# A change to a kernel

A Trainium2 kernel in raw Bass. Each change is traced through the code before it is run; then its result is given, and at the end why.

## The inputs

From the reference program:

~~~python
kernel_name = 'mk_decoder_preln_d1_seqx_r4_586e8d'
~~~

The reference program's inputs, by name, type and shape:

~~~text
x: float32 [4, 512, 256]
ctx_1024: float32 [4, 512, 256]
mask_BxS2_bk1: bool [4, 512]
L0_attn_W_Q: float32 [16, 64, 256]
L0_attn_W_K: float32 [16, 64, 256]
L0_attn_W_V: float32 [16, 64, 256]
L0_attn_W_O: float32 [16, 256, 64]
L0_xattn_Wq: float32 [256, 256]
L0_xattn_bq: float32 [256]
L0_xattn_Wk: float32 [256, 256]
L0_xattn_bk: float32 [256]
L0_xattn_Wv: float32 [256, 256]
L0_xattn_bv: float32 [256]
L0_xattn_Wo: float32 [256, 256]
L0_xattn_bo: float32 [256]
L0_ffn_wqkv: float32 [2, 256, 1536]
L0_ffn_q_scale: float32 [2, 64]
L0_ffn_k_scale: float32 [2, 64]
L0_ffn_wo: float32 [2, 512, 256]
L0_ffn_ln_g: float32 [2, 256]
L0_ffn_ln_b: float32 [2, 256]
L0_ffn_w1: float32 [2, 256, 1364]
L0_ffn_b1: float32 [2, 1364]
L0_ffn_w2: float32 [2, 682, 256]
L0_ffn_b2: float32 [2, 256]
~~~

## The kernel

This version passes the check below. Parts that the changes do not touch are left out, as marked.

~~~python
from contextlib import ExitStack
import numpy as np
import concourse.bass as bass
from concourse import mybir
F32 = mybir.dt.float32
F32R = mybir.dt.float32r
U8 = mybir.dt.uint8
ALU = mybir.AluOpType
ACT = mybir.ActivationFunctionType
AX = mybir.AxisListType
P = 128
B, S, D = 4, 512, 256
T = S // P
# ... lines 14 to 18 left out
XH, XDH = 16, 16
DEPTH, FH, FDH = 2, 8, 64
INNER = FH * FDH
FPAIRS = FH // 2
HID = int(D * 4 * 2 / 3)
NF = 6
FT = -(-HID // NF)
# ... lines 26 to 28 left out
NEG = -1e30
LN_EPS = 1e-5
# ... lines 31 to 37 left out
LOC = 2 * P
# ... lines 39 to 43 left out
def constants():
    ident = np.eye(P, dtype=np.float32)
    i = np.arange(P)[:, None]
    j = np.arange(P)[None, :]
    causal = np.zeros((P, S), np.float32)
    causal[:, S - P:] = np.where(j <= i, 0.0, NEG)
    local = np.concatenate([np.where(i <= j, 0.0, NEG), np.where(j <= i, 0.0, NEG)], 1).astype(np.float32)
    heads = (i // XDH == j // XDH).astype(np.float32)
    half = np.arange(0, FDH, 2, dtype=np.float32)
    inv_freq = (1.0 / np.float32(10000.0) ** (half / np.float32(FDH))).astype(np.float32)
    t = np.arange(S, dtype=np.float32)
    freqs = t[:, None] * inv_freq[None, :]
    freqs = np.concatenate([freqs, freqs], -1)
    base = ((half + np.float32(0.4 * FDH)) / np.float32(1.4 * FDH)).astype(np.float32)
    power = ((t - S // 2) / np.float32(W // 2)).astype(np.float32)
    scale = (base[None, :] ** power[:, None]).astype(np.float32)
    scale = np.concatenate([scale, scale], -1)
    cos, sin = np.cos(freqs), np.sin(freqs)
# ... lines 62 to 71 stand in the diff
        def sem(name):
            return ctx.enter_context(nc.semaphore(name))
        def sbt(stack, name, shape, dt=F32):
            return stack.enter_context(nc.sbuf_tensor(name, shape, dt))
        psum = [ctx.enter_context(nc.psum_tensor(f"psum{i}", [P, 512], F32)) for i in range(8)]
        full = [sem(f"full{i}") for i in range(8)]
        read = [sem(f"read{i}") for i in range(8)]
        ident = sbt(ctx, "ident", [P, P])
        neg_half = sbt(ctx, "neg_half", [P, 16])
# ... lines 81 to 83 left out
        y = sbt(ctx, "y", [P, B, T, D])
# ... lines 85 to 92 left out
        stats = sbt(ctx, "stats", [P, 2, T, 12])
        mv = sbt(ctx, "mv", [P, 2, T, 2])
        rstd = sbt(ctx, "rstd", [P, 2, T])
# ... lines 96 to 110 left out
        heads = sbt(ab, "heads", [P, P])
# ... lines 112 to 125 left out
        causal = sbt(ab, "causal", [P, S])
# ... lines 127 to 143 left out
        kv = sbt(r1, "kv", [P, 2, T, 2 * D])
        xn = sbt(r1, "xn", [P, 2, T, D])
        kf = sbt(r1, "kf", [P, 2, T, D])
        ktmp = sbt(r1, "ktmp", [P, T, D])
# ... lines 148 to 153 left out
        w1_lo = sbt(ctx, "w1_lo", [P, E2, 2 * HID], F32R)
        w1_hi = sbt(ctx, "w1_hi", [P, E2, 2 * HID], F32R)
        w2 = sbt(ctx, "w2", [FT, NF, D])
        wo = sbt(ctx, "wo", [P, FPAIRS, D])
        lng = sbt(ctx, "lng", [P, DEPTH, E2])
# ... lines 159 to 165 stand in the diff
        hn = sbt(ctx, "hn", [P, T, D])
        wqk_next = sbt(ctx, "wqk_next", [P, 2, E2, INNER])
        hnT_hi = sbt(ctx, "hnT_hi", [P, E2, S], F32R)
        hnT_lo = sbt(ctx, "hnT_lo", [P, E2, S], F32R)
        raw = ExitStack()
        hnT = sbt(raw, "hnT", [P, E2, S])
# ... lines 172 to 175 left out
        local = sbt(ctx, "local", [P, LOC])
# ... lines 177 to 199 left out
        ld_causal = sem("ld_causal")
        ld_local, ld_const, ld_xw, ld_wo = sem("ld_local"), sem("ld_const"), sem("ld_xw"), sem("ld_wo")
        ld_ctx = [sem(f"ld_ctx{b}") for b in range(B)]
        ld_x = [sem(f"ld_x{b}") for b in range(B)]
        ld_aw = sem("ld_aw")
        x_hi, a_hi, a_lo = sem("x_hi"), sem("a_hi"), sem("a_lo")
        set0 = sem("set0")
        ln_stats, ln_mv = sem("ln_stats"), sem("ln_mv")
        ln_eps, ln_rstd = sem("ln_eps"), sem("ln_rstd")
        ln_done = sem("ln_done")
        q_hi, k_hi, k_both = sem("q_hi"), sem("k_hi"), sem("k_both")
        k_zero = sem("k_zero")
        s_neg, s_rden = sem("s_neg"), sem("s_rden")
        s_exp, s_prob = sem("s_exp"), sem("s_prob")
        k_keep, k_min, k_fin, k_ss, k_rec, k_done = (
            sem(n) for n in ("k_keep", "k_min", "k_fin", "k_ss", "k_rec", "k_done"))
        k_exp, k_sq, k_sqrt = sem("k_exp"), sem("k_sq"), sem("k_sqrt")
        q_relu, q_exp, q_sq = sem("q_relu"), sem("q_exp"), sem("q_sq")
        q_fin, q_max, kvs_done = sem("q_fin"), sem("q_max"), sem("kvs_done")
        q_rn, bo_done = sem("q_rn"), sem("bo_done")
        x2_st = sem("x2_st")
        ld_rot, ld_small, ld_wqkv, ld_lwo, ld_w1, ld_w2 = (
# ... lines 222 to 228 stand in the diff
        h_hi = sem("h_hi")
        l_tab, l_ss, l_ssm, l_neg, l_rden = (
# ... lines 231 to 237 stand in the diff
        passed_v, passed_p = sem("passed_v"), sem("passed_p")
        NU = PAIRS * B
        K_DMAS = 16 * 2 * 2
        def use_s(u, h, k):
            return k, 2 * u + h
# ... lines 243 to 256 left out
        plan = {}
        def take(key, bank):
            plan[key] = (bank, count[bank])
            count[bank] += 1
        STEPS = DEPTH * B
        SET1 = 2
        UNITS = STEPS * FPAIRS
# ... lines 264 to 270 stand in the diff
                    "q3@1 Tqk2@1 fb2 k3@1 tab@5 fa3 hid4@-1 Ta2 hid5@-1 weights@2 hT@2")
        STEP_ACT = ("Tqk0@1 v1@1 AV0 hnT@-1 q2@1 v2@1 Ta1 ea2 Tb1 k2@1 eb2 hid0@-1 hid1@-1 hid2@-1 "
                    "hid3@-1 Tqk1@1 q3@1 ea3 k3@1 Tqk2@1 AV1 hid4@-1 Ta2 hid5@-1 weights@2 hT@2 eb3 "
                    "Tqk3@1 q0@2 Tb2 v3@1 k0@2 Ta3 q1@2 AV2 ea0@1 Tb3 k1@2 wparts AV3 Ta0@1 eb0@1 ea1@1 "
# ... lines 275 to 281 stand in the diff
                name, _, lead = token.partition("@")
                n = m + int(lead or 0)
                what = name[:2] if name[:2] == "w2" else name.rstrip("012345")
                i = int(name[len(what):] or 0)
# ... lines 286 to 292 left out
                if what in ("ea", "eb", "fa", "fb", "Ta", "Tb"):
                    items.append(({"e": "exp", "f": "soft", "T": "T"}[what[0]], u, "ab".index(what[1])))
                if what in ("Tqk", "wo", "hid", "w2"):
# ... lines 296 to 305 left out
        cross = [("awo", 0), ("norm2", 0), ("kv", 0), ("keys", 0), ("awo", 1), ("x1T", 0), ("norm2", 1), ("kv", 1),
# ... lines 307 to 309 left out
                 ("KV", 3), ("x1T", 2), ("x1T", 3), ("weights", 0), ("hT", 0), ("xq", 2), ("qadd", 2), ("kvs", 2),
# ... lines 311 to 313 left out
                 ("qkv", 0, 2, "q"), ("qkv", 0, 2, "k"), ("Tqk", 0, 1), ("qkv", 0, 2, "v"), ("qkv", 0, 3, "q"),
                 ("qkv", 0, 3, "k"), ("Tqk", 0, 2), ("qkv", 0, 3, "v"), ("hT", 1), ("qkv", 1, 0, "q"),
                 ("Tqk", 0, 3), ("Sa", 0), ("qkv", 1, 0, "k"), ("Sb", 0), ("qkv", 1, 0, "v"), ("exp", 0, 0),
                 ("exp", 0, 1), ("soft", 0, 0), ("soft", 0, 1)]
# ... lines 318 to 324 stand in the diff
        def order_of(cycle):
            middle = [item for m in range(-2, STEPS + 2) for item in step_items(cycle, m) if item not in placed]
            return cross + middle + closing
        pe_order, dve_order, act_order, pool_order = (
# ... lines 329 to 331 left out
        def turn(key, which):
            take(key, banks[which][turns[which] % len(banks[which])])
            turns[which] += 1
        for what, *at in pe_order:
            if what == "awo":
                for tp in range(2):
                    turn(("awo", at[0], tp), "a")
            if what == "kv":
                for t in range(T):
                    turn(("kv", at[0], t), "c")
            if what == "KV":
                turn((what, *at), "x")
            if what in ("xq", "xo", "xw"):
                for e in range(2):
                    turn((what, at[0], e), "x")
            if what in ("x1T", "hT", "hnT"):
                for e in range(E2):
                    turn((what, at[0], e), "t")
            if what == "qkv":
                turn((at[2], at[0], at[1]), "g")
            if what == "wo" and at[0] < STEPS - 1 or what in ("wo_early", "w2"):
                turn((what.split("_")[0], *at), "g")
# ... lines 354 to 361 stand in the diff
            if what == "T":
                turn(("T", *at, 0), "t")
                turn(("T", *at, 1), "t")
            if what == "AV":
                turn(("O", at[0]), "g")
            if what in ("Sa", "Sb"):
                take(("S", at[0], 0, what), 0)
                take(("S", at[0], 1, what), 1)
        def wait_free(pe, use):
            bank, n = use
            if not (isinstance(n, int) and n == 0):
                pe.wait_ge(read[bank], n)
            return psum[bank]
        def wait_full(eng, use):
            bank, n = use
            eng.wait_ge(full[bank], n + 1)
            return psum[bank]
        def wait_read(eng, use):
            bank, n = use
            eng.wait_ge(read[bank], n + 1)
# ... lines 382 to 396 left out
        def _(sp):
# ... lines 398 to 402 left out
            sp.dma_start(ident[:, :], a["c_ident"]).then_inc(ld_const, 16)
            quad_weights(0)
            load_x(1)
            sp.dma_start(causal[:, :], a["c_causal"]).then_inc(ld_causal, 16)
# ... lines 407 to 415 left out
            sp.dma_start(heads[:, :], a["c_heads"]).then_inc(ld_xw, 16)
            def layer_w1(l):
                sp.dma_start(w1_raw[:, :, :], a["w1"][l].rearrange("(k p) c -> p k c", p=P)).then_inc(ld_w1, 16)
            def layer_wo(l):
                sp.dma_start(wo[:, :, :], a["wo"][l].rearrange("(k p) c -> p k c", p=P)).then_inc(ld_lwo, 16)
            def layer_w2(l):
                main = a["w2"][l, 0:FT * (NF - 1), :].rearrange("(k p) c -> p k c", p=FT)
                sp.dma_start(w2[:, 0:NF - 1, :], main).then_inc(ld_w2, 16)
                sp.dma_start(w2[0:FL, NF - 1, :], a["w2"][l, FT * (NF - 1):HID, :]).then_inc(ld_w2, 16)
# ... lines 425 to 449 left out
            sp.dma_start(local[:, :], a["c_local"]).then_inc(ld_local, 16)
# ... lines 451 to 460 left out
            layer_w1(0)
            layer_w2(0)
            for l in range(DEPTH):
                sp.dma_start(lng[:, l, :], a["ln_g"][l]).then_inc(ld_small, 16)
# ... lines 465 to 471 stand in the diff
            layer_wqkv(1, 0, wqk_next[:, 0])
            layer_wqkv(1, 1, wqk_next[:, 1])
            for e in range(E2):
                wait_full(sp, plan["hnT", B - 3, e])
            layer_wqkv(1, 2, wv_next[:, :, :])
            for tp in range(2):
                wait_read(sp, plan["wo", B - 1, tp])
# ... lines 479 to 481 left out
            for tp in range(2):
                wait_full(sp, plan["w2", B - 1, tp])
# ... lines 484 to 490 left out
            for b in range(B):
                dst = out[b].rearrange("(t p) e -> p t e", p=P)
                if b < B - 2:
                    sp.wait_ge(fin_done, b + 1)
                    sp.dma_start(dst, y[:, b, :, :]).then_inc(out_st, 16)
                else:
                    for tp in range(2):
                        wait_read(sp, plan["w2", STEPS - B + b, tp])
                        rows = slice(2 * tp, 2 * tp + 2)
                        sp.dma_start(dst[:, rows], y[:, b, rows, :]).then_inc(out_st, 16)
            sp.wait_ge(out_st, 16 * (B + 2))
        @block.gpsimd
        def _(pool):
            pool.memset(neg_half[:, :], -0.5).then_inc(set0, 1)
            pool.memset(k_rest[:, :, :].bitcast(F32), 0.0).then_inc(k_zero, 1)
            pool.wait_ge(set0, 1)
            def norm_rstd(n):
                pool.wait_ge(ln_mv, T * (n + 1))
                pool.tensor_scalar(rstd[:, n % 2, :], mv[:, n % 2, :, 1], LN_EPS, None, ALU.add).then_inc(ln_eps, 1)
# ... lines 510 to 532 left out
            def query_norms(s):
                pool.wait_ge(q_max, s + 1)
                pool.tensor_tensor(qss[:, s % 2, :], qss[:, s % 2, :], neg_half[:, 0:E2], ALU.pow).then_inc(q_rn, 1)
# ... lines 536 to 539 left out
            def local_probabilities(u, h):
# ... lines 541 to 545 left out
                pool.tensor_tensor(pr, pr, r, ALU.mult).then_inc(l_prob, 1)
            def rotate_q(m, t):
                wait_read(pool, plan["q", m, t])
                q3 = ra[:, t % 2, 0, :]
                pool.tensor_tensor(q3, q3, rb[:, 0, :], ALU.add).then_inc(l_q, 1)
            def inverse_norms(m, t, i):
                pool.wait_ge(l_ssm, 2 * (T * m + t) + i + 1)
                pool.tensor_tensor(rn[:, m % 2, t, i, :], ss[:, i, :], neg_half[:, 0:FH], ALU.pow).then_inc(l_rn, 1)
            def rotate_k(m, t):
# ... lines 555 to 557 left out
                pool.tensor_tensor(k3, k3, rb[:, 1, :], ALU.add).then_inc(l_kadd, 1)
                inverse_norms(m, t, 1)
                pool.wait_ge(l_rn, 2 * n)
                pool.wait_ge(l_kadd, n)
                k3 = k3.rearrange("p (h d) -> p h d", d=FDH)
# ... lines 563 to 572 stand in the diff
                if b == 0:
                    pool.wait_ge(ld_small, 16 * (3 * DEPTH + 1 + l))
                if m >= STEPS - 2:
                    pool.wait_ge(x2_ld[b], 16)
                    xb = x2[:, b, :, :]
                    for t in range(T):
                        ins = pool.tensor_tensor(xb[:, t, :], xb[:, t, :], b2[:, :], ALU.add)
                    ins.then_inc(x2_b2, 1)
                    pool.wait_ge(x2_b2, m - (STEPS - 2) + 1)
                    pool.tensor_tensor(y[:, b, :, :], y[:, b, :, :], xb, ALU.add).then_inc(f_b2, 1)
                else:
                    for t in range(T):
                        ins = pool.tensor_tensor(y[:, b, t, :], y[:, b, t, :], b2[:, :], ALU.add)
                    ins.then_inc(f_b2, 1)
            def final_sum(b):
                for tp in range(2):
                    wait_read(pool, plan["w2", STEPS - B + b, tp])
                pool.wait_ge(x2_ld[b], 16)
                pool.tensor_tensor(y[:, b, :, :], y[:, b, :, :], x2[:, b, :, :], ALU.add).then_inc(fin_done, 1)
# ... lines 592 to 615 left out
        def _(act):
# ... lines 617 to 634 left out
            def evac_v(u, j):
                bank = wait_full(act, use_v(u))
                b, i = divmod(j % QUNITS, 2)
                copy(v[:, b % 2, 2 * i:2 * i + 2, :], bank[:, :].rearrange("p (t c) -> p t c", c=2 * P))\
                    .then_inc(read[use_v(u)[0]], 1)
# ... lines 640 to 646 left out
            def evac_pT(u, n):
# ... lines 648 to 651 left out
                copy(pT[:, h, at:at + w], bank[:, 0:w]).then_inc(read[use_t(u, h, k)[0]], 1)
# ... lines 653 to 693 left out
            def evac_x1T(b):
                for e in range(E2):
                    bank = wait_full(act, plan["x1T", b, e])
                    copy(xnT[:, e, b, :], bank[:, :]).then_inc(read[plan["x1T", b, e][0]], 1)
# ... lines 698 to 704 left out
            def queries(s):
                for e in range(E2):
                    bank = wait_full(act, plan["xq", s, e])
                    act.activation(qr[:, e, :], bank[:, :], ACT.Relu, bias=xbq[:, e:e + 1]).then_inc(q_relu, 1)
# ... lines 709 to 716 left out
            def evac_xo(b):
                for e in range(E2):
                    use = plan["xo", b, e]
                    bank = wait_full(act, use)
                    copy(oxT[:, b % 2, e, :], bank[:, :]).then_inc(read[use[0]], 1)
# ... lines 722 to 730 left out
            def evac_hT(m):
                for e in range(E2):
                    bank = wait_full(act, plan["hT", m, e])
                    copy(hT_hi[:, e, e:S + e], bank[:, :]).then_inc(h_hi, 1)
            def qkv_tile(m, t, what):
                use = plan[what, m, t]
                bank = wait_full(act, use)
                if what == "v":
                    copy(lv[:, m % 2, t, :], bank[:, :]).then_inc(read[use[0]], 1)
# ... lines 740 to 744 left out
            def evac_tq(m, t):
                use = plan["Tq", m, t]
                src = wait_full(act, use)[:, :].rearrange("p (j s) -> p j s", s=P)
                dst = lqT[:, t] if m % 2 else lqT[:, :, t]
                copy(dst, src).then_inc(read[use[0]], 1)
# ... lines 750 to 758 left out
            def evac_T(u, h):
                use = plan["T", u, h, 0]
                bank = wait_full(act, use)
                copy(lpT[:, h, 0:S], bank[:, :]).then_inc(read[use[0]], 1)
            def evac_O(u):
                use = plan["O", u]
                bank = wait_full(act, use)
                copy(loT[:, FPAIRS - 1 - u % FPAIRS, :], bank[:, :]).then_inc(read[use[0]], 1)
# ... lines 767 to 780 left out
            def gates(m, f):
# ... lines 782 to 786 left out
                act.activation(gl[0:rows, f % GELU_T, :], bank[0:rows, :], ACT.Gelu,
                               bias=b1[0:rows, m // B, 1, f:f + 1]).then_inc(read[use[0]], 1)
# ... lines 789 to 824 left out
        def _(dve):
# ... lines 826 to 883 left out
            def attention_slot(u, j, ahead, z, c=None):
# ... lines 885 to 906 left out
                dve.tensor_copy(z, bank[:, :]).then_inc(read[use_z(u)[0]], 1)
# ... lines 908 to 947 left out
            dve.tensor_scalar(xkeep[:, :, :], xmask[:, :, :], -1.0, 1.0, ALU.mult, ALU.add).then_inc(k_keep, 1)
            def add_attention(b):
                dve.wait_ge(ld_x[b], 32)
                for tp in range(2):
# ... lines 952 to 954 left out
                    dve.tensor_tensor(xs, bank[:, :].rearrange("p (t e) -> p t e", e=D), xs, ALU.add)\
                        .then_inc(read[use[0]], 1)
# ... lines 957 to 965 left out
            def add_kv_bias(b):
                for t in range(T):
                    use = plan["kv", b, t]
                    bank = wait_full(dve, use)
                    dve.tensor_tensor(kv[:, b % 2, t, :], bank[:, :], xbkv[:, :], ALU.add).then_inc(read[use[0]], 1)
                for t in range(T):
                    wait_read(dve, plan["kv", b, t])
                dve.tensor_scalar(ktmp[:, :, :], kv[:, b % 2, :, 0:D], 0.0, None, ALU.min).then_inc(k_min, 1)
            def keys(b):
                k = kv[:, b % 2, :, 0:D]
                dve.wait_ge(k_exp, b + 1)
                dve.scalar_tensor_tensor(kf[:, b % 2, :, :], k, 0.0, ktmp[:, :, :], ALU.max, ALU.add).then_inc(k_fin, 1)
                dve.wait_ge(k_sq, b + 1)
                norm = knorm[:, b % 2, :, :]
# ... lines 980 to 983 left out
                dve.tensor_scalar(norm, norm, NORM_EPS, None, ALU.max).then_inc(k_rec, 1)
                dve.wait_ge(k_rec, 3 * b + 1)
                dve.reciprocal(norm, norm).then_inc(k_rec, 1)
# ... lines 987 to 989 left out
                dve.tensor_tensor(norm, norm, keep, ALU.mult).then_inc(k_rec, 1)
# ... lines 991 to 994 left out
                dve.tensor_tensor(k3, k3, r, ALU.mult).then_inc(k_done, 1)
            def mask_kv(b):
# ... lines 997 to 1000 left out
                ins.then_inc(read[use[0]], 1)
            def queries(s):
                for e in range(E2):
# ... lines 1004 to 1006 left out
                    dve.tensor_scalar(qm[:, e, :], bank[:, :], xbq[:, e:e + 1], 0.0, ALU.add, ALU.min)\
                        .then_inc(read[use[0]], 1)
            def add_queries(s):
                for e in range(E2):
                    dve.wait_ge(q_exp, 2 * s + e + 1)
                    dve.tensor_tensor(qT[:, s % 2, e, :], qr[:, e, :], qm[:, e, :], ALU.add).then_inc(q_fin, 1)
# ... lines 1013 to 1020 left out
            def add_cross(b):
                dve.wait_ge(bo_done, b + 1)
                for tp in range(2):
# ... lines 1024 to 1026 left out
                    dve.tensor_tensor(xs, bank[:, :].rearrange("p (t e) -> p t e", e=D), xs, ALU.add)\
                        .then_inc(read[use[0]], 1)
                for tp in range(2):
                    wait_read(dve, plan["xw", b, tp])
                norm_stats(norm_no["y", b], x[:, b])
            def tables(l):
                H = FDH // 2
                for i in range(2):
                    sc = qk_scale[:, l, i, :].rearrange("p (o d) -> p o d", o=1)
                    by = 1.0 if i else QK_SCALE
                    dve.scalar_tensor_tensor(tab[l][:, 2 * i, :, :], rot[:, 2 * i, :, :], by,
                                             sc.broadcast_to([P, T, FDH]), ALU.mult, ALU.mult).then_inc(l_tab, 1)
                    for lo, other in ((0, H), (H, 0)):
                        dve.scalar_tensor_tensor(tab[l][:, 2 * i + 1, :, lo:lo + H], rot[:, 2 * i + 1, :, lo:lo + H],
                                                 by, sc[:, :, other:other + H].broadcast_to([P, T, H]),
                                                 ALU.mult, ALU.mult).then_inc(l_tab, 1)
# ... lines 1043 to 1048 left out
            def evac_hT(m):
                for e in range(E2):
# ... lines 1051 to 1053 left out
                    dve.tensor_tensor(hT_lo[:, e, e:S + e], bank[:, :], hT_hi[:, e, e:S + e], ALU.subtract)\
                        .then_inc(read[use[0]], 1)
            def qkv_tile(m, t, what):
# ... lines 1057 to 1070 left out
                dve.tensor_tensor(rb[:, i, :].rearrange("p (h a d) -> p h a d", a=2, d=FDH // 2), swapped, sin,
                                  ALU.mult).then_inc(read[use[0]], 1)
# ... lines 1073 to 1079 left out
            def evac_tk(m, t):
                use = plan["Tk", m, t]
                bank = wait_full(dve, use)
                dst = lkT[:, t] if m % 2 else lkT[:, :, t]
                dve.tensor_copy(dst, bank[:, :].rearrange("p (j s) -> p j s", s=P)).then_inc(read[use[0]], 1)
# ... lines 1085 to 1089 left out
            def rest_of_hnT(m):
                for e in range(E2):
                    dve.wait_ge(hn_hi, E2 * m + e + 1)
                    wait_read(dve, plan["hnT", m, e])
                    dve.tensor_tensor(hnT_lo[:, e, :], hnT[:, e, :], hnT_hi[:, e, :], ALU.subtract).then_inc(hn_lo, 1)
            def local_scores(u, part):
                m, j = divmod(u, FPAIRS)
                for h in range(2):
# ... lines 1098 to 1106 left out
                    ins.then_inc(read[use[0]], 1)
# ... lines 1108 to 1111 left out
                for h in range(2):
                    for part in WINDOWS:
                        wait_read(dve, plan["S", u, h, part])
                    dve.scalar_tensor_tensor(lneg[:, u % 2, h, :], lmax[:, u % 2, h, :], -1.0,
                                             rn[:, m % 2, :, 0, 2 * j + h], ALU.mult, ALU.mult).then_inc(l_neg, 1)
# ... lines 1117 to 1119 left out
            def evac_T(u, h):
                use = plan["T", u, h, 1]
                bank = wait_full(dve, use)
                dve.tensor_copy(lpT[:, h, S:LOC_N], bank[:, 0:LOC_N - S]).then_inc(read[use[0]], 1)
            def add_to_y(what, m, tp):
                use = plan[what, m, tp]
                bank = wait_full(dve, use)
                ys = y[:, m % B, 2 * tp:2 * tp + 2, :]
                dve.tensor_tensor(ys, bank[:, :].rearrange("p (t e) -> p t e", e=D), ys, ALU.add)\
                    .then_inc(read[use[0]], 1)
# ... lines 1130 to 1157 stand in the diff
                wait_read(dve, plan["w1g", m, f])
                bank = wait_full(dve, use)
                rows = frows(f)
                dve.scalar_tensor_tensor(hid[0:rows, f, :], bank[0:rows, :], b1[0:rows, m // B, 0, f:f + 1],
                                         gl[0:rows, f % GELU_T, :], ALU.add, ALU.mult).then_inc(read[use[0]], 1)
# ... lines 1163 to 1224 left out
        def _(pe):
            mm = pe.matmul
# ... lines 1227 to 1230 left out
            def transposed_x(b):
                pe.wait_ge(ln_done, b + 1)
                for e in range(E2):
# ... lines 1234 to 1236 left out
                    ins.then_inc(full[use_x(b, e)[0]], 1)
            def project_qk(u, b, j, c, i):
# ... lines 1239 to 1242 left out
                product(bank[:, :], [(w[:, i, e, cols], x[:, b, e, :]) for e in range(E2)
                                     for w, x in ((aw_hi, xnT_lo), (aw_lo, xnT_hi), (aw_hi, xnT_hi))])\
                    .then_inc(full[use[0]], 1)
            def project_v(u, b, j, c):
# ... lines 1247 to 1254 left out
                ins.then_inc(full[use[0]], 1)
            def scores(u, h):
# ... lines 1257 to 1260 left out
                for k, blocks in enumerate(S_TILES):
# ... lines 1262 to 1269 left out
                    ins.then_inc(full[k], 1)
            def transposes(u, j, n):
# ... lines 1272 to 1282 left out
                ins.then_inc(full[use[0]], 1)
            def weighted_values(u, j):
# ... lines 1285 to 1296 left out
                ins.then_inc(full[5], 1)
# ... lines 1298 to 1340 left out
            def attention_output(b):
# ... lines 1342 to 1344 left out
                for tp in range(2):
# ... lines 1346 to 1351 left out
                    ins.then_inc(full[use[0]], 1)
            def keys_values(b):
# ... lines 1354 to 1356 left out
                for t in range(T):
                    use = plan["kv", b, t]
                    bank = wait_free(pe, use)
                    product(bank[:, :], [(ctxT[:, b % 2, e, t * P:(t + 1) * P], xwkv[:, e, :]) for e in range(E2)])\
                        .then_inc(full[use[0]], 1)
            def norm2_T(b):
                pe.wait_ge(ln_done, norm_no["norm2", b] + 1)
                for e in range(E2):
# ... lines 1365 to 1368 left out
                    ins.then_inc(full[use[0]], 1)
            def k_t_v(b):
# ... lines 1371 to 1377 left out
                ins.then_inc(full[use[0]], 1)
            def queries(s):
                for e in range(E2):
                    wait_read(pe, plan["x1T", s, e])
                for c in range(E2):
                    use = plan["xq", s, c]
                    bank = wait_free(pe, use)
                    product(bank[:, :], [(xwq[:, e, c * P:(c + 1) * P], xnT[:, e, s, :]) for e in range(E2)])\
                        .then_inc(full[use[0]], 1)
            def cross_values(b):
                pe.wait_ge(kvs_done, 2 * (b + 1))
                for e in range(E2):
                    use = plan["xo", b, e]
                    bank = wait_free(pe, use)
                    product(bank[:, :], [(kvs[:, b % 2, e, :], qT[:, b % 2, e, :])]).then_inc(full[use[0]], 1)
            def cross_output(b):
                for e in range(E2):
                    wait_read(pe, plan["xo", b, e])
                for tp in range(2):
# ... lines 1397 to 1402 left out
                    ins.then_inc(full[use[0]], 1)
            def transposed_y(m):
                l, b = divmod(m, B)
                if l:
                    for tp in range(2):
                        wait_read(pe, plan["w2", m - B, tp])
                else:
                    pe.wait_ge(ln_done, norm_no["y", b] + 1)
                for e in range(E2):
# ... lines 1412 to 1415 left out
                    ins.then_inc(full[use[0]], 1)
            def qkv_tile(m, t, what):
                l = m // B
                if t == 0:
                    if what == "q":
                        for e in range(E2):
                            wait_read(pe, plan["hT", m, e])
                    if m % B == 0:
                        pe.wait_ge(w_lo, 3 * l + "qkv".index(what) + 1)
# ... lines 1425 to 1428 left out
                product(bank[:, :], [(h[:, e, rows], w[:, e, cols]) for e in range(E2)
                                     for h, w in ((hT_lo, wqkv_hi), (hT_hi, wqkv_lo), (hT_hi, wqkv_hi))])\
                    .then_inc(full[use[0]], 1)
            def transposed_qk(m, t):
                for i, (what, done) in enumerate((("Tq", l_q), ("Tk", l_k))):
# ... lines 1434 to 1438 left out
                    ins.then_inc(full[use[0]], 1)
            def local_scores(u, part):
# ... lines 1441 to 1446 left out
                for w in WINDOWS[part]:
# ... lines 1448 to 1451 left out
                    for h in range(2):
# ... lines 1453 to 1455 left out
                        if w == WINDOWS[part][-1]:
                            ins.then_inc(full[plan["S", u, h, part][0]], 1)
                    at += n
            def local_transposes(u, h):
                pe.wait_ge(l_prob, 2 * u + h + 1)
                for k in range(2):
# ... lines 1462 to 1469 left out
                    ins.then_inc(full[use[0]], 1)
            def local_values(u):
# ... lines 1472 to 1478 left out
                for c in range(T):
                    n = LOC if c < T - 1 else P
                    for h in range(2):
                        rows = slice(h * FDH, (h + 1) * FDH)
                        cols = slice((2 * j + h) * FDH, (2 * j + h + 1) * FDH)
                        ins = mm(bank[rows, c * P:c * P + n], lv[:, m % 2, c, cols],
                                 lpT[:, h, c * LOC:c * LOC + n], start=c == 0, stop=c == T - 1, skip_group_check=True)
                ins.then_inc(full[use[0]], 1)
            def output_part(m, tp, pairs=range(FPAIRS)):
# ... lines 1488 to 1490 left out
                use = plan["wo", m, tp]
                bank = wait_free(pe, use) if 0 in pairs else psum[use[0]]
                for i in range(2):
                    t = 2 * tp + i
                    for k in pairs:
                        ins = mm(bank[:, i * D:(i + 1) * D], loT[:, FPAIRS - 1 - k, t * P:(t + 1) * P], wo[:, k, :],
# ... lines 1497 to 1520 stand in the diff
                    pe.wait_ge(hn_lo, E2 * (m + 1))
                    if m % B == 0:
                        pe.wait_ge(w1_lo_ok, E2 * (m // B + 1))
                rows = frows(f)
                for what, lo in (("w1g", HID + f * FT), ("w1a", f * FT)):
                    use = plan[what, m, f]
                    bank = wait_free(pe, use)
                    product(bank[0:rows, :], [(w[:, e, lo:lo + rows], h[:, e, :]) for e in range(E2)
                                              for w, h in ((w1_hi, hnT_lo), (w1_lo, hnT_hi), (w1_hi, hnT_hi))])\
                        .then_inc(full[use[0]], 1)
            def second_part(m, tp):
# ... lines 1532 to 1541 left out
                ins.then_inc(full[use[0]], 1)
            for what, *at in pe_order:
# ... lines 1544 to 1557 left out
                if what == "hT":
# ... lines 1559 to 1566 left out
                    local_transposes(*at)
                if what == "AV":
                    local_values(*at)
                if what == "wo_early":
                    output_part(*at, range(FPAIRS - 1))
# ... lines 1572 to 1578 stand in the diff
                    hidden_part(*at)
                if what == "w2":
                    second_part(*at)
def kernel(x, ctx_1024, mask_BxS2_bk1, L0_attn_W_Q, L0_attn_W_K, L0_attn_W_V, L0_attn_W_O, L0_xattn_Wq, L0_xattn_bq,
           L0_xattn_Wk, L0_xattn_bk, L0_xattn_Wv, L0_xattn_bv, L0_xattn_Wo, L0_xattn_bo, L0_ffn_wqkv, L0_ffn_q_scale,
# ... lines 1584 to 1586 left out
    def by_quads(w):
        return np.asarray(w).reshape(QUADS, 2 * P, E2, P).transpose(0, 3, 2, 1)
    def by_rows(w):
        return np.asarray(w).reshape(*np.shape(w)[:-1], E2, P).swapaxes(-1, -2)
    def hidden_rows(w):
        parts = np.asarray(w).reshape(DEPTH, 2, HID)
# ... lines 1593 to 1620 left out
~~~

## The check

Each version is built for the chip and then run in the instruction-level simulator with its race detector on. The run must end, and the outputs must be finite and agree with the reference within bounds. A version can fail by a data race, a semaphore race, a deadlock, NaN or inf, wrong values, a read of memory that it has not written, or a refusal by the build. The simulator fills memory that was never written with NaN and refuses most reads of bytes that still belong to an earlier tile.

## Change 1, to the kernel above

~~~diff
--- before.py
+++ after.py
@@ -62,10 +62,10 @@
     sign = np.where(np.arange(FDH) < FDH // 2, -1.0, 1.0).astype(np.float32)
     rot = np.stack([cos * scale, sin * sign * scale, cos / scale, sin * sign / scale])
     rot = rot.reshape(4, T, P, FDH).transpose(2, 0, 1, 3).astype(np.float32)
-    shift = np.zeros((P, 2, P), np.float32)
-    shift[:, 0, :] = i == j - 1
-    shift[P - 1, 1, 0] = 1.0
-    return {"c_ident": ident, "c_causal": causal, "c_local": local, "c_heads": heads, "c_shift": shift,
+    band = np.zeros((P, 4 * P), np.float32)
+    band[:, P:2 * P] = 0.5 * np.eye(P)
+    band[0, 3 * P:] = 1.0
+    return {"c_ident": ident, "c_causal": causal, "c_local": local, "c_heads": heads, "c_band": band,
             "c_rot": np.ascontiguousarray(rot)}
 def build(nc, a, out, x2_dram):
     with ExitStack() as ctx:
@@ -159,7 +159,12 @@
         lnb = sbt(ctx, "lnb", [P, DEPTH, E2])
         b1 = sbt(ctx, "b1", [FT, DEPTH, 2, NF])
         b2 = sbt(ctx, "b2", [P, D])
-        shift = sbt(ctx, "shift", [P, 2, P])
+        band = sbt(ctx, "band", [P, 4 * P])
+        half = sbt(ctx, "half", [P, 2, T, 2])
+        moments = sbt(ctx, "moments", [P, 2, T])
+        gap = sbt(ctx, "gap", [P, 2, T])
+        later = sbt(ctx, "later", [P, 2, T])
+        start = sbt(ctx, "start", [P, 1])
         raw = ExitStack()
         wv_next = sbt(raw, "wv_next", [P, E2, INNER])
         raw.close()
@@ -222,7 +227,7 @@
             sem(n) for n in ("ld_rot", "ld_small", "ld_wqkv", "ld_lwo", "ld_w1", "ld_w2"))
         x2_b2 = sem("x2_b2")
         set1 = sem("set1")
-        ld_shift = sem("ld_shift")
+        ld_band = sem("ld_band")
         w_hi, w_lo = sem("w_hi"), sem("w_lo")
         w1_hi_ok, w1_lo_ok = sem("w1_hi_ok"), sem("w1_lo_ok")
         hn_hi, hn_lo = sem("hn_hi"), sem("hn_lo")
@@ -231,7 +236,8 @@
             sem(n) for n in ("l_tab", "l_ss", "l_ssm", "l_neg", "l_rden"))
         l_sq, l_exp = sem("l_sq"), sem("l_exp")
         l_q, l_rn, l_kadd, l_k, l_prob = (sem(n) for n in ("l_q", "l_rn", "l_kadd", "l_k", "l_prob"))
-        f_stats, f_mv, f_hn = (sem(n) for n in ("f_stats", "f_mv", "f_hn"))
+        f_stats, f_half, f_mean, f_gap, f_var, f_later, f_hn = (
+            sem(n) for n in ("f_stats", "f_half", "f_mean", "f_gap", "f_var", "f_later", "f_hn"))
         f_eps, f_rstd, f_b2 = (sem(n) for n in ("f_eps", "f_rstd", "f_b2"))
         x2_ld = [sem(f"x2_ld{b}") for b in range(B)]
         fin_done, out_st = sem("fin_done"), sem("out_st")
@@ -264,7 +270,7 @@
         STEP_PE = ("v2@1 hnT@-1 q2@1 Ta1 k2@1 Tb1 Sa3 hid0@-1 Tqk1@1 hid1@-1 Sb3 hid2@-1 hid3@-1 q3@1 "
                    "AV1 Tqk2@1 k3@1 hid4@-1 Ta2 hid5@-1 v3@1 hT@2 w20@-1 Tqk3@1 q0@2 Tb2 Sa0@1 AV2 "
                    "Sb0@1 Ta3 k0@2 q1@2 w21@-1 Tb3 k1@2 Sa1@1 AV3 Sb1@1 Ta0@1 wo0 wo1 v0@2 sh Tb0@1 "
-                   "v1@2 Sa2@1 AV0@1 Sb2@1 Tqk0@2")
+                   "v1@2 Sa2@1 back AV0@1 Sb2@1 Tqk0@2")
         STEP_DVE = ("w20@-2 Tqk3 Tb2@-1 Sa0 fb3@-1 q0@1 Sb0 k0@1 Ta3@-1 q1@1 w21@-2 Tb3@-1 fa0 Sa1 k1@1 "
                     "wparts@-1 fb0 Sb1 wo0@-1 wo1@-1 Ta0 stats@-1 norm@-1 Tb0 fa1 Sa2 apply@-1 Tqk0@1 "
                     "fb1 Sb2 hnT@-1 Ta1 q2@1 Sa3 Tb1 k2@1 hid0@-1 fa2 hid1@-1 hid2@-1 Tqk1@1 Sb3 hid3@-1 "
@@ -275,7 +281,7 @@
                     "Tb0@1 eb1@1 v0@2")
         STEP_POOL = ("bias k3@2 fb2@1 fa3@1 fb3@1 q0@3 k0@3 fa0@2 q1@3 fb0@2 k1@3 norm@1 fa1@2 fb1@2 q2@3 "
                      "k2@3 fa2@2 q3@3")
-        MLP = ("stats", "sh", "norm", "apply", "hnT", "hT", "bias")
+        MLP = ("stats", "sh", "norm", "back", "apply", "hnT", "hT", "bias")
         def step_items(cycle, m):
             items = []
             for token in cycle.split():
@@ -318,7 +324,7 @@
         norm_no = {key: B + i for i, key in enumerate(k for k in cross if k[0] in ("norm2", "y"))}
         assert [k[1:] for k in cross if k[0] in ("awo", "xw")] == [k[1:] for k in norm_no]
         closing = [("sum", 0), ("sum", 1), ("wo_early", 7, 0), ("AV", UNITS - 1), ("wo_early", 7, 1), ("wo", 7, 0),
-                   ("wo", 7, 1), ("stats", 7), ("sh", 7), ("norm", 7), ("w2", 6, 0), ("apply", 7), ("w2", 6, 1),
+                   ("wo", 7, 1), ("stats", 7), ("sh", 7), ("norm", 7), ("w2", 6, 0), ("back", 7), ("apply", 7), ("w2", 6, 1),
                    ("hnT", 7), ("w1", 7, 0), ("w1", 7, 1), ("w1", 7, 2), ("w1", 7, 3), ("w1", 7, 4), ("bias", 7),
                    ("w1", 7, 5), ("w2", 7, 0), ("w2", 7, 1)]
         placed = set(cross) | set(closing)
@@ -354,8 +360,8 @@
             if what == "w1":
                 turn(("w1g", *at), "g")
                 turn(("w1a", *at), "g")
-            if what == "sh":
-                turn(("sh", *at), "g")
+            if what in ("sh", "back"):
+                turn((what, *at), "g")
             if what == "Tqk":
                 turn(("Tq", *at), "t")
                 turn(("Tk", *at), "t")
@@ -465,7 +471,7 @@
                 sp.dma_start(lnb[:, l, :], a["ln_b"][l]).then_inc(ld_small, 16)
                 sp.dma_start(b1[:, l, :, :], a["b1"][l]).then_inc(ld_small, 16)
             sp.dma_start(b2[:, :], a["b2"][0].partition_broadcast(P)).then_inc(ld_small, 16)
-            sp.dma_start(shift[:, :, :], a["c_shift"]).then_inc(ld_shift, 16)
+            sp.dma_start(band[:, :], a["c_band"]).then_inc(ld_band, 16)
             def layer_wqkv(l, c, dst):
                 cols = slice(c * INNER, (c + 1) * INNER)
                 sp.dma_start(dst, a["wqkv"][l, :, cols].rearrange("(k p) c -> p k c", p=P)).then_inc(ld_wqkv, 16)
@@ -563,10 +569,10 @@
                 r = rn[:, m % 2, t, 1, :].rearrange("p (h o) -> p h o", o=1).broadcast_to([P, FH, FDH])
                 pool.tensor_tensor(k3, k3, r, ALU.mult).then_inc(l_k, 1)
             def mlp_rstd(m):
-                pool.wait_ge(f_mv, T * (m + 1))
-                pool.tensor_scalar(rstd[:, 0, :], mv[:, 0, :, 1], LN_EPS, None, ALU.add).then_inc(f_eps, 1)
+                pool.wait_ge(f_var, m + 1)
+                pool.tensor_scalar(rstd[:, 0, :], gap[:, 1, :], LN_EPS, None, ALU.add).then_inc(f_eps, 1)
                 pool.wait_ge(f_eps, m + 1)
-                pool.tensor_tensor(rstd[:, 0, :], rstd[:, 0, :], neg_half[:, 0:T], ALU.pow).then_inc(f_rstd, 1)
+                pool.tensor_tensor(moments[:, 1, :], rstd[:, 0, :], neg_half[:, 0:T], ALU.pow).then_inc(f_rstd, 1)
             def mlp_bias(m):
                 l, b = divmod(m, B)
                 pool.wait_ge(f_hn, m + 1)
@@ -1130,28 +1136,43 @@
             def mlp_stats(m):
                 for tp in range(2):
                     wait_read(dve, plan["wo", m, tp])
-                for t in range(T):
-                    dve.bn_stats(stats[:, 0, t, 0:6], y[:, m % B, t, 0:P]).then_inc(f_stats, 1)
+                for k in range(2):
+                    for t in range(T):
+                        dve.bn_stats(stats[:, 0, t, 6 * k:6 * k + 6], y[:, m % B, t, k * P:(k + 1) * P])\
+                            .then_inc(f_stats, 1)
+                dve.wait_ge(f_stats, 2 * T * (m + 1))
+                for k in range(2):
+                    for t in range(T):
+                        dve.bn_aggr(half[:, k, t, :], stats[:, 0, t, 6 * k:6 * k + 6]).then_inc(f_half, 1)
             def mlp_norm(m):
-                bank = wait_full(dve, plan["sh", m])
-                for t in range(T):
-                    dve.bn_stats(stats[:, 0, t, 6:12], bank[:, t * P:(t + 1) * P]).then_inc(f_stats, 1)
-                dve.wait_ge(f_stats, 2 * T * (m + 1))
-                for t in range(T):
-                    dve.bn_aggr(mv[:, 0, t, :], stats[:, 0, t, :]).then_inc(f_mv, 1)
+                use = plan["sh", m]
+                moved = wait_full(dve, use)[:, 0:2 * T].rearrange("p (t c) -> p t c", c=2)
+                dve.wait_ge(f_half, 2 * T * (m + 1))
+                dve.scalar_tensor_tensor(gap[:, 0, :], half[:, 0, :, 0], 0.5, moved[:, :, 0], ALU.mult, ALU.subtract)\
+                    .then_inc(f_gap, 1)
+                dve.scalar_tensor_tensor(moments[:, :, :].rearrange("p c t -> p t c"), half[:, 0, :, :], 0.5, moved,
+                                         ALU.mult, ALU.add).then_inc(f_mean, 1)
+                dve.wait_ge(f_gap, 2 * m + 1)
+                dve.tensor_tensor(gap[:, 1, :], gap[:, 0, :], gap[:, 0, :], ALU.mult).then_inc(f_gap, 1)
+                dve.wait_ge(f_mean, m + 1)
+                dve.wait_ge(f_gap, 2 * m + 2)
+                dve.tensor_tensor(gap[:, 1, :], gap[:, 1, :], moments[:, 1, :], ALU.add).then_inc(f_var, 1)
             def mlp_apply(m):
                 b = m % B
-                dve.wait_ge(f_mv, T * (m + 1))
                 dve.wait_ge(f_rstd, m + 1)
-                use = plan["sh", m]
-                bank = psum[use[0]]
+                use = plan["back", m]
+                bank = wait_full(dve, use)
+                dve.tensor_scalar(later[:, :, :].rearrange("p c t -> p (c t)"), bank[:, 0:2 * T], 2.0, None, ALU.mult)\
+                    .then_inc(f_later, 1)
+                dve.scalar_tensor_tensor(start[:, :], moments[:, 0, 0:1], -1.0, moments[:, 1, 0:1], ALU.mult, ALU.mult)\
+                    .then_inc(read[use[0]], 1)
                 for t in range(T):
-                    ins = dve.tensor_scalar(hn[:, t, P:D], bank[:, t * P:(t + 1) * P], mv[:, 0, t, 0:1],
-                                            rstd[:, 0, t:t + 1], ALU.subtract, ALU.mult)
-                ins.then_inc(read[use[0]], 1)
+                    ins = dve.tensor_scalar(hn[:, t, 0:P], y[:, b, t, 0:P], moments[:, 0, t:t + 1],
+                                            moments[:, 1, t:t + 1], ALU.subtract, ALU.mult)
+                dve.wait_ge(f_later, m + 1)
                 for t in range(T):
-                    ins = dve.tensor_scalar(hn[:, t, 0:P], y[:, b, t, 0:P], mv[:, 0, t, 0:1], rstd[:, 0, t:t + 1],
-                                            ALU.subtract, ALU.mult)
+                    ins = dve.tensor_scalar(hn[:, t, P:D], y[:, b, t, P:D], later[:, 0, t:t + 1],
+                                            later[:, 1, t:t + 1], ALU.subtract, ALU.mult)
                 ins.then_inc(f_hn, 1)
             def hidden(m, f):
                 use = plan["w1a", m, f]
@@ -1497,24 +1518,35 @@
                                  start=i == 0 and k == 0, stop=i == 1 and k == FPAIRS - 1, skip_group_check=True)
                 if FPAIRS - 1 in pairs:
                     ins.then_inc(full[use[0]], 1)
-            def shifted_half(m):
+            def moved_on(m):
                 if m == 0:
-                    pe.wait_ge(ld_shift, 16)
-                for tp in range(2):
-                    wait_read(pe, plan["wo", m, tp])
+                    pe.wait_ge(ld_band, 16)
+                pe.wait_ge(f_half, 2 * T * (m + 1))
                 use = plan["sh", m]
                 bank = wait_free(pe, use)
-                mm(bank[:, :].rearrange("p (t e) -> p t e", e=P), shift[:, 0, :], y[:, m % B, :, P:D], start=True,
-                   stop=False, skip_group_check=True)
-                mm(bank[:, P:T * P].rearrange("p (t e) -> p t e", e=P), shift[:, 1, :], y[:, m % B, 0:T - 1, P:D],
-                   start=False, stop=True, skip_group_check=True).then_inc(full[use[0]], 1)
+                mm(bank[:, 0:2 * T].rearrange("p (t c) -> p t c", c=2), band[:, P - 1:2 * P - 1], half[:, 1, :, :],
+                   start=True, stop=False, skip_group_check=True)
+                mm(bank[:, 2:2 * T].rearrange("p (t c) -> p t c", c=2), band[:, 2 * P - 1:3 * P - 1],
+                   half[:, 1, 0:T - 1, :], start=False, stop=True, skip_group_check=True).then_inc(full[use[0]], 1)
+            def moved_back(m):
+                pe.wait_ge(f_rstd, m + 1)
+                use = plan["back", m]
+                bank = wait_free(pe, use)
+                dst = bank[:, 0:2 * T].rearrange("p (c t) -> p c t", c=2)
+                mm(dst, band[:, P + 1:2 * P + 1], moments[:, :, :], start=True, stop=False, skip_group_check=True)
+                mm(dst[:, :, 0:T - 1], band[:, 1:P + 1], moments[:, :, 1:T], start=False, stop=True,
+                   skip_group_check=True).then_inc(full[use[0]], 1)
             def transposed_norm(m):
                 pe.wait_ge(f_hn, m + 1)
                 for e in range(E2):
                     use = plan["hnT", m, e]
                     bank = wait_free(pe, use)
+                    if e:
+                        mm(bank[:, 0:1], band[:, 3 * P:4 * P], start[:, :], start=True, stop=True)
                     for t in range(T):
-                        ins = pe.transpose(bank[:, t * P:(t + 1) * P], hn[:, t, e * P:(e + 1) * P], ident[:, :])
+                        n = P if t < T - 1 else P - e
+                        ins = pe.transpose(bank[:, t * P + e:t * P + e + n], hn[0:n, t, e * P:(e + 1) * P],
+                                           ident[0:n, 0:n])
                     ins.then_inc(full[use[0]], 1)
             def hidden_part(m, f):
                 if f == 0:
@@ -1572,7 +1604,9 @@
                 if what == "wo":
                     output_part(*at, range(FPAIRS - 1, FPAIRS) if at[0] == STEPS - 1 else range(FPAIRS))
                 if what == "sh":
-                    shifted_half(*at)
+                    moved_on(*at)
+                if what == "back":
+                    moved_back(*at)
                 if what == "hnT":
                     transposed_norm(*at)
                 if what == "w1":
~~~

### Trace

**Step 1. The hunks in order.**
- Constants: `shift` [P,2,P] becomes `band` [P,4P], with 0.5·I in columns P..2P-1 and ones in row 0 of columns 3P..4P-1.
- SBUF: `band`, `half`, `moments`, `gap`, `later`, `start` replace `shift`.
- Semaphores: `ld_band` for `ld_shift`; `f_half, f_mean, f_gap, f_var, f_later` for `f_mv`.
- Orders: a `back` token in `STEP_PE`, in `MLP` and in `closing`.
- PSUM plan: `sh` and `back` each take a turn on the "g" banks.
- SP: the load of `band`.
- Pool: `mlp_rstd` reads `gap[:, 1]` and writes `moments[:, 1]`.
- DVE: `mlp_stats`, `mlp_norm`, `mlp_apply` rewritten.
- PE: `moved_on`, `moved_back`, a new `transposed_norm`, and the dispatch.

**Step 2. Do the band slices select the intended rows?** The nonzero entry of row i lies at column P+i. `band[:, P - 1:2 * P - 1]` gives output column i+1, so out[j] = 0.5·in[j-1], and out[0] gets nothing. `band[:, 2 * P - 1:3 * P - 1]` leaves only i = 127 at output 0, and it ends at column 3P-2, before the ones. `band[:, P + 1:2 * P + 1]` gives out[j] = 0.5·in[j+1]. `band[:, 1:P + 1]` leaves only i = 0 at output 127. All four are the shifts wanted, with the factor 0.5.

**Step 3. Is the algebra right?** `moved` holds half the mean and half the variance of the previous token's second half, and zero at token 0. `gap[:, 0]` is 0.5·m1 - 0.5·m2, and `moments` receives the average mean and the average variance. `gap[:, 1]` ends as gap² plus the average variance, which is the variance over the 256 joined values. Pool adds eps and raises to -0.5 into `moments[:, 1]`. `later` is 2.0 times the moved-back pair, which undoes the 0.5. The values agree.

**Step 4. `transposed_norm`.** For e = 1, tile t goes to columns t·128+1 onward; t = 3 writes 127 columns, 385..511, inside the bank. The operands are `hn[0:127]` and `ident[0:127, 0:127]`, which fit `in.T @ identity`. Column 0 comes from a matmul with the ones row, giving `start[0]` = -mean·rstd of token 0 in every partition. Could a transpose's `first_mm` erase column 0? The Trainium skill's PSUM page says it clears bits and not data, and nothing accumulates there afterwards. The column survives.

**Step 5. Order of the new SBUF tensors.** `half` is written by `bn_aggr(...).then_inc(f_half, 1)`, eight increments a step, and PE waits `f_half, 2 * T * (m + 1)`, that is 8 for m = 0. Its next overwrite comes after DVE has waited for `full` of `sh`, so PE has finished reading. `stats` makes eight increments a step against a wait of 8(m+1). `moments[:, 1]` is read by DVE before `f_var`, and Pool waits `f_var` before writing it. PE reads `moments` after `f_rstd`, and DVE overwrites it next step only after `full` of `back`. `later` is guarded by `dve.wait_ge(f_later, m + 1)`. `start` is written before the operation that raises `f_hn`, for which PE waits. No unordered pair appears here.

**Step 6. Legality and space.** Each `scalar_tensor_tensor` in `mlp_norm` has one PSUM tensor and one SBUF tensor. Pool touches only `gap`, `rstd`, `moments` and `neg_half`, all SBUF. `band` adds 1024 bytes per partition over `shift`, and the small tensors add under 200. The full total cannot be formed from the printed lines. Semaphores grow by four, with no sign of nearing the limit.

**Step 7. PSUM release counts, a line per use.** The plan does `plan[key] = (bank, count[bank])` and `count[bank] += 1` for every use. PE enters a later use n with `pe.wait_ge(read[bank], n)`. Every "g" use therefore needs exactly one increment of `read[bank]`.
- `back`: the `start` operation carries `.then_inc(read[use[0]], 1)` with `use = plan["back", m]`. It follows the DVE read of the bank on the same queue. One increment.
- `sh`: the old code released it in `mlp_apply`, with `use = plan["sh", m]` and `ins.then_inc(read[use[0]], 1)`. That block is removed, and the name `use` in the new `mlp_apply` refers to `back`.

Does the new `mlp_norm` release `sh`? Its four instructions increment `f_gap`, `f_mean`, `f_gap` and `f_var`. `use` appears there only in `wait_full(dve, use)`. No printed line increments `read` for `plan["sh", m]`.

**Step 8. Could an unprinted line do it?** Unprinted lines are untouched by the change. In the passing version the printed `mlp_apply` already gave `sh` its one release. Nothing in the new text sends a second increment to that bank.

**Step 9. The consequence with numbers.** Let `sh` of m = 0 be use n of bank g. The n uses before it raise `read[g]` to n, and PE passes `wait_free` and writes. DVE reads through `moved` and goes on; `read[g]` stays at n. The next holder of that bank is use n+1, so PE must wait for `read[g] >= n+1`.

The "g" turns after `sh` in `STEP_PE` run v1, back, AV0 and onward through q, k, v, wo, w1 and w2, cycling over at most eight banks. The list `banks` is left out, but the turn returns within that many uses, so the return is certain. Only use n+1 and later ones could raise `read[g]`, and PE has not written them.

PE's queue is in order, so everything behind that wait stops. DVE, ACT and Pool then stop on `full` or on semaphores downstream, and SP stops at its `wait_read` lines for `w2`. If the repeated bank came before `back` itself, the stop would simply be sooner.

**Step 10. Could something else fail before this?** Until the stop, the bank of `sh(0)` has no later writer, so no PSUM conflict can arise there. The operands up to that point are legal as traced, and all read data is written first. No output store can complete with wrong values, because the final sums lie beyond the stop.

**Step 11. Weighing.** The missing release of the `sh` bank is met on every schedule at the first reuse of that bank after m = 0. Space remains a small open point, since the total is not visible. The forecast is a hang: PE waits forever on `read` of the "g" bank that `sh` used.

Verdict before the run: it deadlocks (chance of passing: 2 in 100).

### Result

The version deadlocked.

~~~text
DeadlockException: Deadlock detected!
simulate(): machine quiescent with 25 timeline(s) still parked — deadlock:
  core 0 I-2074: parked on SemWait { wait: SyncWait { sync_type: semaphore, id: 103, ant_name: Some("full3"), wait_mode: sem_ge_imm, wait_value: Some(95), wait_reg: None }, receive_overhead_ns: 8 }
  core 0 I-275: parked on SemWait { wait: SyncWait { sync_type: semaphore, id: 103, ant_name: Some("full3"), wait_mode: sem_ge_imm, wait_value: Some(109), wait_reg: None }, receive_overhead_ns: 0 }
  core 0 I-4848: parked on SemWait { wait: SyncWait { sync_type: semaphore, id: 178, ant_name: Some("hn_hi"), wait_mode: sem_ge_imm, wait_value: Some(1), wait_reg: None }, receive_overhead_ns: 11 }
  core 0 I-695: parked on SemWait { wait: SyncWait { sync_type: semaphore, id: 110, ant_name: Some("read2"), wait_mode: sem_ge_imm, wait_value: Some(82), wait_reg: None }, receive_overhead_ns: 35 }
[cut]
~~~

## Why change 1 failed

Another version passed the same check. Against the failing version:

~~~diff
--- before.py
+++ after.py
@@ -236,8 +236,8 @@
             sem(n) for n in ("l_tab", "l_ss", "l_ssm", "l_neg", "l_rden"))
         l_sq, l_exp = sem("l_sq"), sem("l_exp")
         l_q, l_rn, l_kadd, l_k, l_prob = (sem(n) for n in ("l_q", "l_rn", "l_kadd", "l_k", "l_prob"))
-        f_stats, f_half, f_mean, f_gap, f_var, f_later, f_hn = (
-            sem(n) for n in ("f_stats", "f_half", "f_mean", "f_gap", "f_var", "f_later", "f_hn"))
+        f_stats, f_half, f_gap, f_var, f_later, f_hn = (
+            sem(n) for n in ("f_stats", "f_half", "f_gap", "f_var", "f_later", "f_hn"))
         f_eps, f_rstd, f_b2 = (sem(n) for n in ("f_eps", "f_rstd", "f_b2"))
         x2_ld = [sem(f"x2_ld{b}") for b in range(B)]
         fin_done, out_st = sem("fin_done"), sem("out_st")
@@ -361,7 +361,7 @@
                 turn(("w1g", *at), "g")
                 turn(("w1a", *at), "g")
             if what in ("sh", "back"):
-                turn((what, *at), "g")
+                take((what, *at), ("sh", "back").index(what))
             if what == "Tqk":
                 turn(("Tq", *at), "t")
                 turn(("Tk", *at), "t")
@@ -1151,10 +1151,10 @@
                 dve.scalar_tensor_tensor(gap[:, 0, :], half[:, 0, :, 0], 0.5, moved[:, :, 0], ALU.mult, ALU.subtract)\
                     .then_inc(f_gap, 1)
                 dve.scalar_tensor_tensor(moments[:, :, :].rearrange("p c t -> p t c"), half[:, 0, :, :], 0.5, moved,
-                                         ALU.mult, ALU.add).then_inc(f_mean, 1)
+                                         ALU.mult, ALU.add).then_inc(read[use[0]], 1)
                 dve.wait_ge(f_gap, 2 * m + 1)
                 dve.tensor_tensor(gap[:, 1, :], gap[:, 0, :], gap[:, 0, :], ALU.mult).then_inc(f_gap, 1)
-                dve.wait_ge(f_mean, m + 1)
+                wait_read(dve, use)
                 dve.wait_ge(f_gap, 2 * m + 2)
                 dve.tensor_tensor(gap[:, 1, :], gap[:, 1, :], moments[:, 1, :], ALU.add).then_inc(f_var, 1)
             def mlp_apply(m):
~~~

The deciding rule is in the kernel's code: `take` counts every use of a bank, and `wait_free` makes PE wait until `read[bank]` reaches the number of earlier uses, so each use must be released once.

The change deletes `ins.then_inc(read[use[0]], 1)` from the old `mlp_apply`, where `use` was `plan["sh", m]`. The new `mlp_apply` releases only `plan["back", m]`. The four instructions of the new `mlp_norm` raise `f_gap`, `f_mean`, `f_gap` and `f_var`. So `sh` of m = 0, use n of its bank, leaves `read` at n, and the next holder waits for n+1. PE takes its queue in order, so everything behind stops.

The message shows a wait for `read2` to reach 82; it names no engine or bank use. The wait for `hn_hi` to reach 1 fits a stop at or before the first `hnT`; the `full3` waits are likely downstream of PE.

The repair hangs `.then_inc(read[use[0]], 1)` on the `moments` operation, the last DVE read of `moved`, and `wait_read(dve, use)` takes over the order that `f_mean` gave. The repair also moves `sh` and `back` from the "g" turns to banks 0 and 1 through `take`; that move supplies no release by itself, so the added increment is what removes this fault. By the code, a chip would hang too, since no instruction supplies the increment (not run).

The trace in hindsight. One sentence of step 9 is false: SP does not get as far as its `wait_read` lines for `w2`. Before them it must pass `wait_full(sp, plan["hnT", B - 3, e])`, the `hnT` of m = 1, which PE never produces, as the wait for `hn_hi` to reach 1 shows. The verdict does not rest on that sentence, and the other steps hold. Step 7 decided it: old `mlp_apply` held the only release of `sh`, and the new `use` there names `back`. Step 9 gives the form of PE's wait, one above a count that stays put. It rested on the left-out list `banks`, but any finite cycle of "g" banks returns. Step 8 argued around the left-out lines from the release that the old text already gave. The result settles step 6's doubt about space: the version was built and simulated with the new tensors. The passing version keeps the band slices, the algebra and the column-0 matmul of steps 2 to 4, so those did agree with the reference in the simulator.

To carry over. When a rewrite moves the last read of a counted PSUM bank into another function, check for each planned use that exactly one `read` increment remains, and follow what the name `use` now refers to.
